# A change to a kernel

A Trainium2 kernel in raw Bass. Each change is traced through the code before it is run; then its result is given, and at the end why.

## The inputs

From the reference program:

~~~python
kernel_name = 'mk_decoder_preln_d2_seqx_r8_149c9f'
~~~

The reference program's inputs, by name, type and shape:

~~~text
x: float32 [32, 128, 128]
ctx_1024: float32 [32, 128, 128]
mask_BxS2_ff1: float32 [32, 128]
L0_attn_w_qkv: float32 [384, 128]
L0_attn_w_out: float32 [128, 128]
L0_attn_b_out: float32 [128]
L0_xattn_Wq: float32 [128, 128]
L0_xattn_bq: float32 [128]
L0_xattn_Wk: float32 [128, 128]
L0_xattn_bk: float32 [128]
L0_xattn_Wv: float32 [128, 128]
L0_xattn_bv: float32 [128]
L0_xattn_Wo: float32 [128, 128]
L0_xattn_bo: float32 [128]
L0_ffn_ln1_w: float32 [128]
L0_ffn_ln1_b: float32 [128]
L0_ffn_q_w: float32 [128, 128]
L0_ffn_q_b: float32 [128]
L0_ffn_k_w: float32 [128, 128]
L0_ffn_k_b: float32 [128]
L0_ffn_v_w: float32 [128, 128]
L0_ffn_v_b: float32 [128]
L0_ffn_o_w: float32 [128, 128]
L0_ffn_o_b: float32 [128]
L0_ffn_ln2_w: float32 [128]
L0_ffn_ln2_b: float32 [128]
L0_ffn_router_w: float32 [128, 16]
L0_ffn_fc1_w: float32 [16, 128, 512]
L0_ffn_fc1_b: float32 [16, 512]
L0_ffn_fc2_w: float32 [16, 512, 128]
L0_ffn_fc2_b: float32 [16, 128]
L1_attn_Wq: float32 [128, 128]
L1_attn_Wk: float32 [128, 128]
L1_attn_Wv: float32 [128, 128]
L1_attn_Wo: float32 [128, 128]
L1_xattn_Wq: float32 [128, 128]
L1_xattn_bq: float32 [128]
L1_xattn_Wk: float32 [128, 128]
L1_xattn_bk: float32 [128]
L1_xattn_Wv: float32 [128, 128]
L1_xattn_bv: float32 [128]
L1_xattn_Wo: float32 [128, 128]
L1_xattn_bo: float32 [128]
L1_ffn_Wg: float32 [8, 128]
L1_ffn_W1: float32 [8, 512, 128]
L1_ffn_b1: float32 [8, 512]
L1_ffn_W2: float32 [8, 128, 512]
L1_ffn_b2: float32 [8, 128]
~~~

## The kernel

This version passes the check below. Parts that the changes do not touch are left out, as marked.

~~~python
from contextlib import ExitStack
import numpy as np
import concourse.bass as bass
from concourse import mybir
F32 = mybir.dt.float32
BF16 = mybir.dt.bfloat16
I32 = mybir.dt.int32
U32 = mybir.dt.uint32
ALU = mybir.AluOpType
ACT = mybir.ActivationFunctionType
X_AXIS = mybir.AxisListType.X
B, S, D, H, HD = 32, 128, 128, 16, 8
T = B * S
GROUPS, PER = 4, 4
HALF = 8
# ... lines 16 to 19 left out
F = 512
# ... lines 21 to 32 left out
COL_BQ, COL_BK, COL_BV = 0, 5, 10
COL_LN1W, COL_LN1B, COL_LN2W, COL_LN2B, COL_ONE, COL_ZERO = 15, 16, 17, 18, 19, 20
NCOL = 21
W_SWQ, W_SWK, NW = 20, 21, 22
# ... lines 37 to 44 left out
LOGITS, TOP, CHOICE, PLACES = slice(0, 16), slice(16, 24), slice(24, 26), slice(26, 28)
HALF_ROWS = [slice(0, 64), slice(64, 128)]
# ... lines 47 to 53 stand in the diff
    with ExitStack() as ctx:
        def sb(name, shape, dt=F32):
            return ctx.enter_context(nc.sbuf_tensor(name, shape, dt))
        def sem(name):
            return ctx.enter_context(nc.semaphore(name))
        x_all = sb("x_all", [128, B, D])
        h_all = sb("h_all", [128, B, D])
        weights = sb("weights", [128, NW, 128])
        cols = sb("cols", [128, NCOL])
        out_bias = sb("out_bias", [128, 5, D])
        router = sb("router", [128, 2, 16])
        ident = sb("ident", [128, 128])
        ident_bf = sb("ident_bf", [128, 128], BF16)
# ... lines 67 to 72 stand in the diff
        lower_bf = sb("lower_bf", [128, 128], BF16)
        stats = sb("stats", [128, 2, 6])
# ... lines 75 to 84 left out
        qT = sb("qT", [128, 2, S])
# ... lines 86 to 89 left out
        q_rows = sb("q_rows", [128, 2, 2, HALF, S])
# ... lines 91 to 93 left out
        negmax = sb("negmax", [128, 2, H])
        negmaxT = sb("negmaxT", [H, 2, S])
        probs = sb("probs", [128, 2, H, S])
        masks_f32 = probs[:, 0].rearrange("p h s -> p (h s)")
        o_sb = sb("o_sb", [128, 2, 4, S])
        rden = sb("rden", [128, 2, H])
        att = sb("att", [128, 2, D])
        attT = sb("attT", [128, 2, S])
        bank = [ctx.enter_context(nc.psum_tensor(f"bank{i}", [128, 512], F32)) for i in range(8)]
        rowmax_bank, score_bank, o_bank, ot_bank, kv_bank, misc_bank = (
            bank[0:2], bank[2:4], bank[4], bank[5], bank[6], bank[7])
# ... lines 105 to 112 stand in the diff
        r_rstd = sb("r_rstd", [128, 2])
        r_x = sb("r_x", [128, 2, D])
        r_xT = sb("r_xT", [128, 2, S])
# ... lines 116 to 148 left out
        shift_in = [sem(f"shift_in{p}") for p in range(2)]
        pack1_in_sem = [sem(f"pack1_in{p}") for p in range(2)]
        pack2_in_sem = [sem(f"pack2_in{p}") for p in range(2)]
        tile_in_sem = [sem(f"tile_in{p}") for p in range(2)]
        stored = [sem(f"stored{p}") for p in range(2)]
# ... lines 154 to 160 stand in the diff
         r_xT_done, r_logit_ps, r_logit_done, r_top_done, r_topi_done, r_choice_done, r_onehot_done,
         r_count_ps, r_place_done, r_carry_done, r_placed_done, r_sum_done, r_dest_done, r_kept, sent_done,
# ... lines 163 to 169 stand in the diff
            "r_xT_done r_logit_ps r_logit_done r_top_done r_topi_done r_choice_done r_onehot_done "
            "r_count_ps r_place_done r_carry_done r_placed_done r_sum_done r_dest_done r_kept sent_done "
# ... lines 172 to 212 left out
        def after(eng, semaphore, count):
            if not (isinstance(count, int) and count <= 0):
                eng.wait_ge(semaphore, count)
        def apart(eng, *waits):
            for semaphore, count in waits:
                after(eng, semaphore, count)
            eng.sem_inc(carried[eng.engine])
# ... lines 220 to 226 stand in the diff
        @block.sync
        def _(sp):
            def load_x(c):
                sp.dma_start(x_all[:, 8 * c:8 * c + 8, :],
# ... lines 231 to 237 stand in the diff
            sp.dma_start(carry[:, :, 0], carry_in).then_inc(const_in, 16)
            sp.dma_start(masks_f32, masks_in.rearrange("p m c -> p (m c)")).then_inc(const_in, 16)
            for c in range(1, 4):
                load_x(c)
            sp.wait_ge(setup_done, SETUP)
            def attention(segment):
                def body(n_, t, par):
                    n, e, g, p = sequence(segment, n_, t, par, NORM)
                    cn, c, cg, cp = sequence(segment, n_, t, par, ROW_MAX)
                    if e is not None and STAGES[n]["cross"]:
                        after(sp, kv_ps, g - 1)
                        sp.dma_start(ctxT[:, p, :], ctx_in[:, bass.ts(e, S)]).then_inc(ctx_in_sem[p], 16)
                        if STAGES[n]["mask"] == "keys":
                            after(sp, keyrow_done, e - 1)
# ... lines 252 to 257 stand in the diff
                                         negmaxT[HALF * half:HALF * half + HALF, cp, :]).then_inc(shift_in[cp], 16)
                        zeros = hidden[:].rearrange("p a b c -> p (a b c)")
                        if cn == 0:
                            R = MOE[0]["R"]
                            ends = xin[0].rearrange("(e h p r) d -> e h p (r d)", h=REGION[0] // R, p=128, r=R // 128)
                            sp.dma_start(ends[bass.ds(c // 2, 1), cp * (REGION[0] // R - 1)]
                                         .rearrange("e p w -> (e p) w"), zeros[:, 0:R]).then_inc(zero_in, 16)
                        elif cn == 1:
                            parts = xin[1].rearrange("(c p r) d -> c p (r d)", c=B, r=10)
                            sp.dma_start(parts[bass.ds(c, 1)].rearrange("c p w -> (c p) w"),
                                         zeros[0:parts.shape[1], 0:10 * D]).then_inc(zero_in, 16)
# ... lines 269 to 271 left out
                R, blocks, base = m["R"], m["R"] // 128, sum(x["tiles"] for x in MOE[:l])
# ... lines 273 to 333 left out
        def _(pe):
            def mm(dst, lhsT, rhs, first=True, last=True):
                return pe.matmul(dst, lhsT, rhs, start=first, stop=last)
            def warm_up(n):
                if n:
                    pe.wait_ge(mix_done, 1)
                for _ in range(WARM_UP):
                    mm(kv_bank[:], ident_bf[:], ones_bf[:])
            half = lambda gr: slice(64 * (gr // 2), 64 * (gr // 2) + 64)
            heads_of = lambda gr: slice(PER * (gr % 2), PER * (gr % 2) + PER)
            mask_of = lambda st: {"window": (0, 1), "causal": (2, 3)}.get(st["mask"], (None, None))
            def row_scores(n, b, g, p, gr):
# ... lines 346 to 351 stand in the diff
                    ins = mm(dst[:], ident_bf[:], masks[:, mask_of(st)[0], :], first=False)
                elif st["mask"] == "keys":
                    ins = mm(dst[:], ones_bf[:, 0:128],
                             keyrow_bf[:, p, :].unsqueeze(1).to_broadcast([128, PER, S]), first=False)
                ins.then_inc(rowmax_ps, 1)
            def key_scores(n, b, g, p, gr):
                st, dst = STAGES[n], score_bank[gr % 2]
# ... lines 359 to 364 stand in the diff
                if st["mask"] in ("window", "causal"):
                    ins = mm(dst[:], ident_bf[:], masks[:, mask_of(st)[1], :], first=False)
                elif st["mask"] == "keys":
                    ins = mm(dst[:], keyrow_bf[:, p, :], ones_bf[:], first=False)
                ins.then_inc(score_ps, 1)
            def attention(segment):
                def body(n_, t, par):
                    an, a, ag, ap = sequence(segment, n_, t, par, PROJECT)
                    cn, c, cg, cp = sequence(segment, n_, t, par, ROW_MAX)
                    kn, k, kg, kp = sequence(segment, n_, t, par, KEYS)
                    fn, f, fg, fp = sequence(segment, n_, t, par, FINISH)
                    un, u, ug, up = router_item(segment, n_, t, par, ROUTER)
# ... lines 377 to 386 stand in the diff
                        for j in range(4):
# ... lines 388 to 400 stand in the diff
                        if w is not None:
                            after(pe, r_logit_done, wg + 1)
                            after(pe, r_carry_done, wg)
                        pe.transpose(ot_bank[:, RX_COLS], r_x[:, up, :], ident[:]).then_inc(r_xT_ps, 1)
# ... lines 405 to 417 stand in the diff
                            after(pe, attT_done, fg + 1)
                        mm(ot_bank[:, LOGIT_COLS], r_xT[:, up, :], router[:, layer_of[un], :]).then_inc(r_logit_ps, 1)
                    if w is not None:
# ... lines 421 to 423 left out
                        both, counts, totals = onehot[:, wp].rearrange("p k e -> p (k e)"), COUNT_COLS, TOTAL_COLS
# ... lines 425 to 427 left out
                        else:
                            for k_ in range(2):
                                at = counts.start + 16 * k_
                                mm(ot_bank[:, at:at + 16], lower_bf[:], onehot[:, wp, k_, :], last=not k_)
                                if k_:
                                    mm(ot_bank[:, at:at + 16], ones_bf[:, 0:128], onehot[:, wp, 0, :], first=False)
                            for k_ in range(2):
                                at = totals.start + 16 * k_
# ... lines 436 to 453 stand in the diff
                        src = ctxT if st["cross"] else xT
                        if st["cross"]:
                            pe.wait_ge(ctx_in_sem[ap], (a // 2 + (16 * cross + 1)) * 16)
                        after(pe, xT_done, ag + 1)
                        after(pe, k_done, ag)
                        after(pe, v_done, ag)
                        mm(kv_bank[:, K_COLS], wts(1), src[:, ap, :])
                        if st["rope"]:
                            mm(kv_bank[:, KSW_COLS], weights[:, W_SWK, :], src[:, ap, :])
                        mm(kv_bank[:, V_COLS], src[:, ap, :], wts(2)).then_inc(kv_ps, 1)
# ... lines 464 to 477 left out
            def experts(l):
                m = MOE[l]
                R, blocks, base = m["R"], m["R"] // 128, sum(x["tiles"] for x in MOE[:l])
                pe.wait_ge(resid_done, B * (2 * l + 3))
                pe.wait_ge(max_done, 4 * B * (2 * l + 3))
# ... lines 483 to 523 left out
        def _(act):
            col = lambda i: cols[:, i:i + 1]
            def attention(segment):
# ... lines 527 to 532 left out
                def body(n_, t, par):
# ... lines 534 to 536 left out
                    un, u, ug, up = router_item(segment, n_, t, par, ROUTER)
# ... lines 538 to 540 left out
                    if f is not None:
                        after(act, attT_ps, fg + 1)
                        after(act, y_ps, fg - 1)
                        act.activation(attT[:, fp, :], ot_bank[:, ATT_COLS], ACT.Identity,
                                       bias=col(COL_BV + fn)).then_inc(attT_done, 1)
                    if u is not None:
                        after(act, r_xT_ps, ug + 1)
                        after(act, r_logit_ps, ug - 1)
                        if un == 2:
                            ins = act.activation(r_xT[:, up, :], ot_bank[:, RX_COLS], ACT.Identity,
                                                 bias=col(COL_LN2B), scale=col(COL_LN2W))
                        else:
                            ins = act.activation(r_xT[:, up, :], ot_bank[:, RX_COLS], ACT.Copy)
                        ins.then_inc(r_xT_done, 1)
                    if k is not None:
                        exponential(kg, kp, 2)
                    if a is not None:
                        after(act, xT_ps, ag + 1)
                        after(act, kv_ps, ag - 1)
                        if STAGES[an]["inner"]:
                            ins = act.activation(xT[:, ap, :], misc_bank[:, XT_COLS], ACT.Identity,
                                                 bias=col(COL_LN1B), scale=col(COL_LN1W))
# ... lines 563 to 565 left out
                    if k is not None:
                        exponential(kg, kp, 3)
                    if a is not None:
                        rope_ = STAGES[an]["rope"]
                        after(act, kv_ps, ag + 1)
                        if rope_:
                            after(act, k_done, ag - 1)
                            act.activation(raw[:, ap, 2:4, :],
# ... lines 574 to 580 stand in the diff
                        else:
                            after(act, k_masked_done, ag - 1)
                            after(act, score_ps, 4 * ag - 4)
                            act.activation(kT[:, ap, :], kv_bank[:, K_COLS], ACT.Identity,
                                           bias=col(COL_BK + an)).then_inc(k_done, 1)
                            after(act, q_ps, ag + 1)
# ... lines 587 to 592 stand in the diff
                            ins.then_inc(k_rows_done, 1)
                    if k is not None:
                        after(act, pv_ps, kg + 1)
                        after(act, oT_ps, kg - 1)
                        act.activation(o_sb[:, kp].rearrange("p j q -> p (j q)"), o_bank[:], ACT.Copy) \
                            .then_inc(o_done, 1)
                    if a is not None:
                        after(act, pv_ps, ag - 1)
                        act.activation(v_aug[:, ap, :, 0:HD],
# ... lines 602 to 608 stand in the diff
                            after(act, score_ps, 4 * ag - 4)
                            for half, rows_ in enumerate(HALF_ROWS):
                                ins = act.activation(k_rows[rows_, ap, half, :], kT[rows_, ap, :], ACT.Copy)
                            ins.then_inc(k_rows_done, 1)
# ... lines 613 to 618 left out
            def experts(l):
                m = MOE[l]
                R, base = m["R"], sum(x["tiles"] for x in MOE[:l])
                def body(t, par):
# ... lines 623 to 625 left out
                    if a is not None:
                        g = base + a
                        after(act, fc2_ps, g - 1)
                        for f in range(FCH):
                            after(act, fc1_ps, 4 * g + f + 1)
                            act.activation(hidden[:, p, f, 0:R], bank[f][:, 0:R], ACT.Gelu,
                                           bias=pack1[:, p, F + f:F + f + 1]).then_inc(gelu_done, 1)
                    d, q = item(t, par, 0, m["tiles"])
                    if d is not None:
# ... lines 635 to 637 left out
                        if l == 0:
                            ins = act.activation(rowsT[:, q, 0:R], ot_bank[:, 0:R], ACT.Identity,
                                                 bias=col(COL_LN2B), scale=col(COL_LN2W))
                        else:
                            ins = act.activation(rowsT[:, q, 0:R], ot_bank[:, 0:R], ACT.Copy)
# ... lines 643 to 645 left out
            for l, segment in enumerate(SEGMENTS):
                attention(segment)
                if stop > (2, 5)[l]:
# ... lines 649 to 656 stand in the diff
                ins.then_inc(routed_dve, 1)
                dve.wait_ge(routed_dve, routed[0])
            def attention(segment):
                def body(n_, t, par):
                    mn, m_, mg, mp = sequence(segment, n_, t, par, MIX)
                    en, e, eg, ep = sequence(segment, n_, t, par, NORM)
                    an, a, ag, ap = sequence(segment, n_, t, par, PROJECT)
                    cn, c, cg, cp = sequence(segment, n_, t, par, ROW_MAX)
                    fn, f, fg, fp = sequence(segment, n_, t, par, FINISH)
                    rn, r, rg, rp = router_item(segment, n_, t, par, NORM2)
                    un, u, ug, up = router_item(segment, n_, t, par, ROUTER)
                    wn, w, wg, wp = router_item(segment, n_, t, par, PLACE)
                    def maximum(gr):
                        after(dve, rowmax_ps, 4 * cg + gr + 1)
                        if gr == 0:
                            after(dve, negmaxT_ps, cg - 1)
# ... lines 673 to 678 stand in the diff
                        if en == 0 and isinstance(e, int) and e in (0, 3):
                            for q in range(4) if e else range(1):
# ... lines 681 to 686 left out
                        apart(dve, (aggr_done, eg - 1))
                        dve.bn_stats(stats[:, ep, :], x_all[:, e, :]).then_inc(stats_done, 1)
                    if r is not None:
                        rows_of = h_all if rn == 2 else x_all
# ... lines 691 to 696 stand in the diff
                        after(dve, att_done, fg - 1)
                        dve.reciprocal(rden[:, fp, :].unsqueeze(2), per_head[:, :, HD:HD + 1]).then_inc(rden_done, 1)
                        after(dve, rden_done, fg + 1)
                        after(dve, attT_ps, fg - 1)
                        dve.tensor_tensor(att[:, fp, :].rearrange("p (h d) -> p h d", d=HD),
# ... lines 702 to 709 stand in the diff
                              (xn_done, eg - 1))
                        dve.bn_aggr(meanvar[:, ep, :], stats[:, ep, :]).then_inc(aggr_done, 1)
                    if r is not None:
                        apart(dve, (r_stats_done, rg + 1),
                              (r_vareps_done, rg - 1),
# ... lines 715 to 721 stand in the diff
                        if STAGES[en]["inner"]:
                            after(dve, hidden_kept, e - 1)
                        dve.tensor_scalar(xn[:, ep, :], x_all[:, e, :], meanvar[:, ep, 0:1], rstd[:, ep:ep + 1],
                                          ALU.subtract, ALU.mult).then_inc(xn_done, 1)
                    if r is not None:
                        after(dve, r_rstd_done, rg + 1)
                        after(dve, r_xT_ps, rg - 1)
# ... lines 729 to 742 stand in the diff
                            after(dve, r_count_ps, wg + 1)
                        after(dve, r_kept, ug - 1)
                        dve.tensor_copy(r_row[:, up, LOGITS], ot_bank[:, LOGIT_COLS]).then_inc(r_logit_done, 1)
                    if w is not None:
# ... lines 747 to 753 left out
                        dve.tensor_tensor(carry[:, wl, 1 - wp], per_choice(ot_bank[:, TOTAL_COLS]), carry[:, wl, wp],
                                          ALU.add).then_inc(r_carry_done, 1)
                    if w is not None:
# ... lines 757 to 761 left out
                        for q in range(2):
                            dve.tensor_reduce(r_row[:, wp, PLACES.start + q:PLACES.start + q + 1], placed[:, wp, q],
                                              X_AXIS, ALU.add, negate=bool(wn == 2 and q)).then_inc(r_sum_done, 1)
# ... lines 765 to 771 left out
                    if u is not None:
# ... lines 773 to 784 left out
                        for q in range(2):
                            sign = -1.0 if un == 2 and q else 1.0
                            chosen = r_row[:, up, CHOICE.start + q:CHOICE.start + q + 1]
                            dve.tensor_scalar(onehot[:, up, q, :], iotas[:, 0:16], chosen, sign, ALU.is_equal,
                                              ALU.mult).then_inc(r_onehot_done, 1)
# ... lines 790 to 802 left out
                    if a is not None:
                        if STAGES[an]["mask"] == "keys":
                            dve.wait_ge(key_in_sem[ap], (a // 2 + 1) * 16)
                            after(dve, score_ps, 4 * ag - 4)
                            dve.tensor_scalar(keyrow_bf[0:1, ap, :], keyrow[:, ap, :], BIG / SCALE, -BIG / SCALE,
# ... lines 808 to 837 stand in the diff
                m = MOE[l]
                dve.wait_ge(r_carry_done, B * (l + 1))
                link(dve.scalar_tensor_tensor(out=per_e[:, 0, :], in0=e_row, scalar=-float(REGION[l]),
                                              in1=carry[:, l, 0, 0, :], op0=ALU.mult, op1=ALU.add))
                if l == 0:
                    link(dve.tensor_tensor(second[:], iotas[:, 64:68].unsqueeze(2).to_broadcast([128, 4, 16]),
# ... lines 844 to 846 left out
                    link(dve.tensor_scalar(per_e[:, 1, :], per_e[:, 0, :], float(m["R"]), None, ALU.add))
                    link(dve.tensor_copy(per_ei[:, 0, :], per_e[:, 1, :]))
                    link(dve.tensor_scalar(per_ei[:, 1, :], per_ei[:, 0, :], m["R"].bit_length() - 1, None,
                                           ALU.arith_shift_right))
# ... lines 851 to 862 left out
                    link(dve.scalar_tensor_tensor(out=row, in0=i_tile, scalar=float(m["R"]), in1=row,
                                                  op0=ALU.mult, op1=ALU.add))
                    link(dve.scalar_tensor_tensor(out=row, in0=tile_f[:, 1, :], scalar=-float(m["R"]), in1=row,
                                                  op0=ALU.mult, op1=ALU.add))
# ... lines 867 to 869 left out
                    link(dve.tensor_scalar(per_e[:, 4, :], per_e[:, 4, :], float(m["R"]), None, ALU.mult))
# ... lines 871 to 933 left out
            def experts(l):
                m = MOE[l]
                blocks, base = m["R"] // 128, sum(x["tiles"] for x in MOE[:l])
                def body(t, par):
# ... lines 938 to 954 left out
                    dve.tensor_tensor(rows_out[:, p, 0:blocks, :],
                                      (o_bank, kv_bank)[p][:, 0:128 * blocks].rearrange("p (r d) -> p r d", d=D),
                                      pack2[:, p, F:].unsqueeze(1).to_broadcast([128, blocks, D]),
                                      ALU.add).then_inc(rows_out_done, 1)
# ... lines 959 to 963 left out
            def mix(l, b, p):
                dve.wait_ge(gathered[p], (b // 2 + (16 * l + 1)) * 32)
                dve.scalar_tensor_tensor(out=x_all[:, b, :], in0=moved[:, p, 0, :], scalar=weight[:, 0, bass.ds(b, 1)],
                                         in1=x_all[:, b, :], op0=ALU.mult, op1=ALU.add).then_inc(mix_half, 1)
                dve.wait_ge(mix_half, B * l + b + 1)
                dve.scalar_tensor_tensor(out=x_all[:, b, :], in0=moved[:, p, 1, :], scalar=weight[:, 1, bass.ds(b, 1)],
                                         in1=x_all[:, b, :], op0=ALU.mult, op1=ALU.add).then_inc(mix_done, 1)
# ... lines 971 to 973 left out
            dve.memset(o_bank[:], 0.0).then_inc(setup_done, 1)
            dve.memset(k_rows[:], 0.0).then_inc(k_rows_zero, 1)
            dve.wait_ge(k_rows_zero, 1)
            for half, row in enumerate(MAX_ROW):
                dve.memset(k_rows[row:row + 1, :, half, :], 1.0).then_inc(setup_done, 1)
            dve.memset(ones_e[:], 1.0).then_inc(setup_done, 1)
            dve.wait_ge(const_in, 16 * N_CONST)
            dve.tensor_copy(masks[:].rearrange("p m c -> p (m c)"), masks_f32).then_inc(setup_done, 1)
            dve.tensor_copy(ident_bf[:], ident[:]).then_inc(setup_done, 1)
# ... lines 983 to 999 left out
        def _(pool):
            head_of_row = row_head[:].unsqueeze(2).to_broadcast([128, HALF, S])
            def rsqrt(g, p, variance, to, result, ready, first_done, done, used):
                apart(pool, (ready, g + 1),
                      (done, g - 1))
                pool.tensor_scalar(to[:, p:p + 1], variance[:, p, 1:2], EPS, None, ALU.add).then_inc(first_done, 1)
# ... lines 1006 to 1021 left out
            def attention(segment):
                def body(n_, t, par):
                    en, e, eg, ep = sequence(segment, n_, t, par, NORM)
                    an, a, ag, ap = sequence(segment, n_, t, par, PROJECT)
# ... lines 1026 to 1046 left out
                    if a is not None:
                        if STAGES[an]["rope"]:
# ... lines 1049 to 1053 left out
                            after(pool, k_rows_done, ag - 1)
                            after(pool, k_masked_done, ag - 1)
                            pool.tensor_tensor(kT[:, ap, :], prod[:, ap, 2, :], prod[:, ap, 3, :], ALU.add) \
                                .then_inc(k_done, 1)
                        after(pool, k_done, ag + 1)
# ... lines 1059 to 1064 stand in the diff
                        apart(pool, (r_dest_done, wg + 1),
                              (r_onehot_done, 2 * wg + 2),
                              (r_h_kept, wg + 1))
                        pool.tensor_copy(kept[:, w, :], r_row[:, wp, :]).then_inc(r_kept, 1)
                        first = isinstance(w, int) and w < 2
                        apart(pool, *([] if first and wn == 2 else
# ... lines 1071 to 1087 left out
def constants():
# ... lines 1089 to 1093 left out
    row_head = (p[:, None] % 64) // HD == np.arange(HALF)
    inv_freq = 1.0 / np.float32(10000.0) ** (np.arange(0, HD, 2, dtype=np.float32) / np.float32(HD))
    theta = np.arange(S, dtype=np.float32)[:, None] * inv_freq[None, :].astype(np.float32)
    cos, sin = (np.tile(np.repeat(f(theta), 2, axis=1), (1, H)).T for f in (np.cos, np.sin))
    sign = np.where(p % 2 == 0, -1.0, 1.0)[:, None]
    iotas = np.concatenate([np.tile(np.arange(16), (128, 1)), np.tile(np.arange(48), (128, 1)),
                            np.arange(4)[None, :] * 128 + p[:, None]], 1)
    e = np.arange(16)
# ... lines 1102 to 1108 stand in the diff
    qkv = a["L0_attn_w_qkv"]
# ... lines 1110 to 1112 left out
    swap = np.arange(128) ^ 1
    w += [a["L1_attn_Wq"][:, swap], a["L1_attn_Wk"][:, swap]]
    zero, one = np.zeros(128, np.float32), np.ones(128, np.float32)
    bias = lambda k: [zero, a["L0_xattn_b" + k], a[f"L0_ffn_{k}_b"], zero, a["L1_xattn_b" + k]]
    cols = bias("q") + bias("k") + bias("v") + [a["L0_ffn_ln1_w"], a["L0_ffn_ln1_b"], a["L0_ffn_ln2_w"],
# ... lines 1118 to 1127 left out
    return dict(
        x=a["x"], ctx=a["ctx_1024"].reshape(T, D).T, keymask=a["mask_BxS2_ff1"].reshape(1, T),
        weights=np.stack(w, 1), cols=np.stack(cols, 1), out_bias=np.broadcast_to(np.stack(out_bias), (128, 5, 128)), router=router,
# ... lines 1131 to 1146 left out
~~~

## The check

Each version is built for the chip and then run in the instruction-level simulator with its race detector on. The run must end, and the outputs must be finite and agree with the reference within bounds. A version can fail by a data race, a semaphore race, a deadlock, NaN or inf, wrong values, a read of memory that it has not written, or a refusal by the build. The simulator fills memory that was never written with NaN and refuses most reads of bytes that still belong to an earlier tile.

## Change 1, to the kernel above

~~~diff
--- before.py
+++ after.py
@@ -47,7 +47,7 @@
 MAX_ROW = [64, 32]
 PACK1, PACK2 = F + FCH, F + 128
 def build(nc, x_in, ctx_in, keymask_in, weights_in, cols_in, out_bias_in, router_in, pack0_in, pack1_in,
-          ident_in, masks_in, row_head_in, rope_in, iotas_in, carry_in, lower_in, out, stop=99):
+          ident_in, masks_in, row_head_in, upper_head_in, rope_in, iotas_in, carry_in, lower_in, out, stop=99):
     xin = [nc.dram_tensor(f"expert_in{l}", (ROWS_IN[l], D), F32).ap() for l in range(2)]
     eout = [nc.dram_tensor(f"expert_out{l}", (ROWS_OUT[l], D), F32).ap() for l in range(2)]
     packs = [pack0_in, pack1_in]
@@ -67,6 +67,7 @@
         masks = sb("masks", [128, 4, 512], BF16)
         ones_bf = sb("ones_bf", [128, 512], BF16)
         row_head = sb("row_head", [128, HALF])
+        upper_head = sb("upper_head", [128, HALF])
         rope = sb("rope", [128, 2, 128])
         iotas = sb("iotas", [128, 68])
         lower = sb("lower", [128, 128])
@@ -105,8 +106,8 @@
         XT_COLS, Q_COLS, QSW_COLS = (slice(128 * i, 128 * i + 128) for i in range(3))
         K_COLS, V_COLS, KSW_COLS = (slice(128 * i, 128 * i + 128) for i in range(3))
         ATT_COLS, RX_COLS = slice(0, 128), slice(256, 384)
-        NEGMAX_COLS, LOGIT_COLS, COUNT_COLS, TOTAL_COLS = (slice(128, 256), slice(384, 400), slice(400, 432),
-                                                           slice(432, 464))
+        LOGIT_COLS, COUNT_COLS, TOTAL_COLS = slice(384, 400), slice(400, 432), slice(432, 464)
+        NEGMAX_COLS = slice(0, 128)
         r_stats = sb("r_stats", [128, 2, 6])
         r_meanvar = sb("r_meanvar", [128, 2, 2])
         r_vareps = sb("r_vareps", [128, 2])
@@ -154,7 +155,7 @@
         scattered = [sem(f"scattered{p}") for p in range(2)]
         gathered = [sem(f"gathered{p}") for p in range(2)]
         (stats_done, aggr_done, vareps_done, rstd_done, xn_done, xT_ps, xT_done, q_ps, kv_ps, q_bf_done,
-         q_rows_done, k_done, v_done, k_masked_done, rowmax_ps, max_done, negmaxT_ps, negmaxT_done, k_rows_done,
+         q_rows_done, q_rows1_done, k_done, v_done, k_masked_done, rowmax_ps, max_done, negmaxT_ps, negmaxT_done, k_rows_done,
          score_ps, exp_done, pv_ps, o_done, oT_ps, rden_done, att_done, attT_ps, attT_done, y_ps,
          hidden_kept, h2_done, resid_done, keyrow_done, rawk_done, rawq_done, qprod_done, qT_done,
          kprod_done, biased, r_stats_done, r_aggr_done, r_vareps_done, r_rstd_done, r_x_done, r_h_kept, r_xT_ps,
@@ -163,7 +164,7 @@
          routed_dve, routed_act, index_done, mix_half, mix_done, tile_done, rowsT_ps, rowsT_done,
          fc1_ps, gelu_done, fc2_ps, rows_out_done, written) = (sem(n) for n in (
             "stats_done aggr_done vareps_done rstd_done xn_done xT_ps xT_done q_ps kv_ps q_bf_done "
-            "q_rows_done k_done v_done k_masked_done rowmax_ps max_done negmaxT_ps negmaxT_done k_rows_done "
+            "q_rows_done q_rows1_done k_done v_done k_masked_done rowmax_ps max_done negmaxT_ps negmaxT_done k_rows_done "
             "score_ps exp_done pv_ps o_done oT_ps rden_done att_done attT_ps attT_done y_ps "
             "hidden_kept h2_done resid_done keyrow_done rawk_done rawq_done qprod_done qT_done "
             "kprod_done biased r_stats_done r_aggr_done r_vareps_done r_rstd_done r_x_done r_h_kept r_xT_ps "
@@ -220,7 +221,7 @@
         def start(eng):
             eng.wait_ge(const_in, 16 * N_CONST)
             eng.wait_ge(setup_done, SETUP)
-        N_CONST, SETUP = 11, 14
+        N_CONST, SETUP = 12, 14
         layer_of = {2: 0, 4: 1}
         SEGMENTS = [x for x in ([n for n in seg if n < stop] for seg in ((0, 1, 2), (3, 4))) if x]
         block = ctx.enter_context(nc.Block())
@@ -231,7 +232,7 @@
                              x_in[8 * c:8 * c + 8].rearrange("b t d -> t b d")).then_inc(x_in_sem[c], 16)
             load_x(0)
             for dst, src in ((ident, ident_in), (weights, weights_in), (cols, cols_in), (out_bias, out_bias_in),
-                             (row_head, row_head_in), (rope, rope_in),
+                             (row_head, row_head_in), (upper_head, upper_head_in), (rope, rope_in),
                              (router, router_in), (iotas, iotas_in),
                              (lower, lower_in)):
                 sp.dma_start(dst[:], src).then_inc(const_in, 16)
@@ -252,6 +253,7 @@
                             sp.dma_start(keyrow[:, p, :], keymask_in[:, bass.ts(e, S)]).then_inc(key_in_sem[p], 16)
                     if c is not None:
                         after(sp, negmaxT_done, cg + 1)
+                        after(sp, q_rows1_done, cg + 1)
                         after(sp, score_ps, 4 * cg - 4)
                         for half in range(2):
                             sp.dma_start(q_rows[MAX_ROW[half]:MAX_ROW[half] + 1, cp, half],
@@ -346,6 +348,7 @@
                 st, dst, part, heads = STAGES[n], rowmax_bank[gr % 2], half(gr), heads_of(gr)
                 apart(pe, *([(k_masked_done, g + 1), (q_bf_done, g + 1)] if gr == 0 else []),
                       *([(keyrow_done, b + 1)] if gr == 0 and st["mask"] == "keys" else []),
+                      *([(negmaxT_done, g)] if gr == 1 else []),
                       (max_done, 4 * g + gr - 1))
                 ins = mm(dst[:], q_bf[part, p, :], k_masked[part, p, heads, :], last=st["mask"] is None)
                 if st["mask"] in ("window", "causal"):
@@ -359,6 +362,7 @@
                 if gr == 0:
                     after(pe, k_rows_done, g + 1)
                     after(pe, q_rows_done, g + 1)
+                    after(pe, q_rows1_done, g + 1)
                     after(pe, shift_in[p], (b // 2 + (B // 2 * n + 1)) * 32)
                 after(pe, exp_done, 4 * g + gr - 1)
                 ins = mm(dst[:], k_rows[:, p, gr // 2, :], q_rows[:, p, gr // 2, heads_of(gr), :], last=st["mask"] is None)
@@ -377,10 +381,14 @@
                     wn, w, wg, wp = router_item(segment, n_, t, par, PLACE)
                     if k is not None:
                         key_scores(kn, k, kg, kp, 0)
+                    if c is not None:
+                        row_scores(cn, c, cg, cp, 0)
+                        row_scores(cn, c, cg, cp, 1)
+                    if k is not None:
+                        key_scores(kn, k, kg, kp, 1)
                     if f is not None:
                         after(pe, o_done, fg + 1)
                         after(pe, attT_done, fg)
-                        after(pe, negmaxT_done, fg + 1 + (k is not None))
                         if w is not None:
                             after(pe, r_logit_done, wg + 1)
                             after(pe, r_carry_done, wg)
@@ -388,13 +396,10 @@
                             ins = pe.transpose(ot_bank[:, 128 * j:128 * j + 128], o_sb[:, fp, j, :], ident[:])
                         ins.then_inc(oT_ps, 1)
                     if c is not None:
-                        row_scores(cn, c, cg, cp, 0)
-                        row_scores(cn, c, cg, cp, 1)
-                    if k is not None:
-                        key_scores(kn, k, kg, kp, 1)
-                    if c is not None:
                         row_scores(cn, c, cg, cp, 2)
                         row_scores(cn, c, cg, cp, 3)
+                    if k is not None:
+                        key_scores(kn, k, kg, kp, 2)
                     if u is not None:
                         after(pe, r_x_done, ug + 1)
                         after(pe, att_done, fg + 1 if f is not None else B * (un + 1))
@@ -405,13 +410,19 @@
                     if f is not None:
                         after(pe, att_done, fg + 1)
                         pe.transpose(ot_bank[:, ATT_COLS], att[:, fp, :], ident[:]).then_inc(attT_ps, 1)
-                    if k is not None:
-                        key_scores(kn, k, kg, kp, 2)
                     if a is not None:
                         after(pe, xn_done, ag + 1)
                         after(pe, q_bf_done, ag)
-                        after(pe, q_rows_done, ag)
+                        after(pe, qT_done, ag)
                         pe.transpose(misc_bank[:, XT_COLS], xn[:, ap, :], ident[:]).then_inc(xT_ps, 1)
+                    if c is not None:
+                        after(pe, max_done, 4 * cg + 4)
+                        pe.transpose(rowmax_bank[1][0:H, NEGMAX_COLS], negmax[:, cp], ident[:]).then_inc(negmaxT_ps, 1)
+                    if f is not None:
+                        after(pe, attT_done, fg + 1)
+                        mm(o_bank[:, 0:D], attT[:, fp, :], weights[:, 4 * fn + 3, :]).then_inc(y_ps, 1)
+                    if k is not None:
+                        key_scores(kn, k, kg, kp, 3)
                     if u is not None:
                         after(pe, r_xT_done, ug + 1)
                         if f is not None:
@@ -436,18 +447,6 @@
                                 mm(ot_bank[:, at:at + 16], ones_bf[:, 0:128], onehot[:, wp, 0, :], last=False)
                                 ins = mm(ot_bank[:, at:at + 16], ones_bf[:, 0:128], onehot[:, wp, 1, :], first=False)
                         ins.then_inc(r_count_ps, 1)
-                    if c is not None:
-                        after(pe, max_done, 4 * cg + 4)
-                        after(pe, attT_done, cg - 1)
-                        if u is not None:
-                            after(pe, r_xT_done, ug + 1)
-                        pe.transpose(ot_bank[0:H, NEGMAX_COLS], negmax[:, cp],
-                                     ident[:]).then_inc(negmaxT_ps, 1)
-                    if f is not None:
-                        after(pe, attT_done, fg + 1)
-                        mm(o_bank[:, 0:D], attT[:, fp, :], weights[:, 4 * fn + 3, :]).then_inc(y_ps, 1)
-                    if k is not None:
-                        key_scores(kn, k, kg, kp, 3)
                     if a is not None:
                         st, wts = STAGES[an], (lambda i: weights[:, 4 * an + i, :])
                         cross = sum(x["cross"] for x in STAGES[:an])
@@ -574,7 +573,7 @@
                                            kv_bank[:].rearrange("p (j s) -> p j s", s=S)[:, 0:3:2, :],
                                            ACT.Copy).then_inc(rawk_done, 1)
                             after(act, q_ps, ag + 1)
-                            after(act, q_rows_done, ag - 1)
+                            after(act, qprod_done, a - 1)
                             act.activation(raw[:, ap, 0:2, :],
                                            misc_bank[:].rearrange("p (j s) -> p j s", s=S)[:, 1:3, :],
                                            ACT.Copy).then_inc(rawq_done, 1)
@@ -587,6 +586,10 @@
                             after(act, rowmax_ps, 4 * ag - 4)
                             act.activation(q_bf[:, ap, :], misc_bank[:, Q_COLS], ACT.Identity,
                                            bias=col(COL_BQ + an)).then_inc(q_bf_done, 1)
+                            after(act, q_rows_done, ag - 1)
+                            after(act, q_rows1_done, ag - 1)
+                            act.activation(qT[:, ap, :], misc_bank[:, Q_COLS], ACT.Identity,
+                                           bias=col(COL_BQ + an)).then_inc(qT_done, 1)
                             for half, rows_ in enumerate(HALF_ROWS):
                                 ins = act.activation(k_rows[rows_, ap, half, :], kv_bank[rows_, K_COLS],
                                                      ACT.Identity, bias=cols[rows_, COL_BK + an:COL_BK + an + 1])
@@ -602,7 +605,7 @@
                                        kv_bank[:, V_COLS].rearrange("p (h d) -> p h d", d=HD), ACT.Copy) \
                             .then_inc(v_done, 1)
                         if rope_:
-                            after(act, qT_done, a + 1)
+                            after(act, qT_done, ag + 1)
                             after(act, rowmax_ps, 4 * ag - 4)
                             act.activation(q_bf[:, ap, :], qT[:, ap, :], ACT.Copy).then_inc(q_bf_done, 1)
                             after(act, k_done, ag + 1)
@@ -649,8 +652,6 @@
                     experts(l)
         @block.vector
         def _(dve):
-            half_seqs = [64, HALF, S]
-            head_of_row = lambda rows_: row_head[rows_, :].unsqueeze(2).to_broadcast(half_seqs)
             routed = [0]
             def link(ins):
                 routed[0] += 1
@@ -673,6 +674,8 @@
                         dve.tensor_reduce(negmax[:, cp, PER * gr:PER * gr + PER],
                                           rowmax_bank[gr % 2][:].rearrange("p (h k) -> p h k", k=S),
                                           X_AXIS, ALU.max, negate=True).then_inc(max_done, 1)
+                    if c is not None:
+                        maximum(0)
                     if mn == 3 and m_ is not None:
                         fetch(0, m_, mp)
                     if e is not None:
@@ -691,6 +694,8 @@
                         apart(dve, (resid_done, B * rn + r + 1),
                               (r_aggr_done, rg - 1))
                         dve.bn_stats(r_stats[:, rp, :], rows_of[:, r, :]).then_inc(r_stats_done, 1)
+                    if c is not None:
+                        maximum(1)
                     if f is not None:
                         per_head = ot_bank[:].rearrange("p (h c) -> p h c", c=32)
                         after(dve, oT_ps, fg + 1)
@@ -702,8 +707,6 @@
                                           per_head[:, :, 0:HD],
                                           rden[:, fp, :].unsqueeze(2).to_broadcast([128, H, HD]),
                                           ALU.mult).then_inc(att_done, 1)
-                    if c is not None:
-                        maximum(0)
                     if e is not None:
                         apart(dve, (stats_done, eg + 1),
                               (vareps_done, eg - 1),
@@ -715,7 +718,13 @@
                               (r_x_done, rg - 1))
                         dve.bn_aggr(r_meanvar[:, rp, :], r_stats[:, rp, :]).then_inc(r_aggr_done, 1)
                     if c is not None:
-                        maximum(1)
+                        maximum(2)
+                        maximum(3)
+                    if c is not None:
+                        after(dve, negmaxT_ps, cg + 1)
+                        if not (cn == 0 and isinstance(c, int) and c < 2):
+                            dve.wait_ge(shift_in[cp], (c // 2 + B // 2 * cn) * 32)
+                        dve.tensor_copy(negmaxT[:, cp, :], rowmax_bank[1][0:H, NEGMAX_COLS]).then_inc(negmaxT_done, 1)
                     if e is not None:
                         after(dve, rstd_done, eg + 1)
                         after(dve, xT_ps, eg - 1)
@@ -729,14 +738,6 @@
                         after(dve, r_h_kept, rg - 1)
                         dve.tensor_scalar(r_x[:, rp, :], rows_of[:, r, :], r_meanvar[:, rp, 0:1],
                                           r_rstd[:, rp:rp + 1], ALU.subtract, ALU.mult).then_inc(r_x_done, 1)
-                    if c is not None:
-                        maximum(2)
-                        maximum(3)
-                    if c is not None:
-                        after(dve, negmaxT_ps, cg + 1)
-                        if not (cn == 0 and isinstance(c, int) and c < 2):
-                            dve.wait_ge(shift_in[cp], (c // 2 + B // 2 * cn) * 32)
-                        dve.tensor_copy(negmaxT[:, cp, :], ot_bank[0:H, NEGMAX_COLS]).then_inc(negmaxT_done, 1)
                     if u is not None:
                         after(dve, r_logit_ps, ug + 1)
                         if w is not None:
@@ -808,30 +809,19 @@
                                               ALU.mult, ALU.add).then_inc(keyrow_done, 1)
                         if STAGES[an]["rope"]:
                             after(dve, rawq_done, a + 1)
-                            after(dve, qT_done, a - 1)
+                            after(dve, qT_done, ag - 1)
                             dve.tensor_tensor(prod[:, ap, 0:2, :], raw[:, ap, 0:2, :], rope[:], ALU.mult) \
                                 .then_inc(qprod_done, 1)
                             after(dve, qprod_done, a + 1)
                             after(dve, q_bf_done, ag - 1)
+                            after(dve, q_rows1_done, ag - 1)
                             dve.tensor_tensor(qT[:, ap, :], prod[:, ap, 0, :], prod[:, ap, 1, :], ALU.add) \
                                 .then_inc(qT_done, 1)
-                            after(dve, qT_done, a + 1)
-                            after(dve, score_ps, 4 * ag - 4)
-                            for half, rows_ in enumerate(HALF_ROWS):
-                                ins = dve.tensor_tensor(q_rows[rows_, ap, half],
-                                                        qT[rows_, ap, :].unsqueeze(1).to_broadcast(half_seqs),
-                                                        head_of_row(rows_), ALU.mult)
-                            ins.then_inc(q_rows_done, 1)
-                        else:
-                            after(dve, q_bf_done, ag + 1)
-                            after(dve, score_ps, 4 * ag - 4)
-                            for half, rows_ in enumerate(HALF_ROWS):
-                                ins = dve.scalar_tensor_tensor(
-                                    out=q_rows[rows_, ap, half],
-                                    in0=misc_bank[rows_, Q_COLS].unsqueeze(1).to_broadcast(half_seqs),
-                                    scalar=cols[rows_, COL_BQ + an:COL_BQ + an + 1], in1=head_of_row(rows_),
-                                    op0=ALU.add, op1=ALU.mult)
-                            ins.then_inc(q_rows_done, 1)
+                        after(dve, qT_done, ag + 1)
+                        after(dve, score_ps, 4 * ag - 4)
+                        dve.tensor_tensor(q_rows[0:64, ap, 0], qT[0:64, ap, :].unsqueeze(1).to_broadcast([64, HALF, S]),
+                                          row_head[0:64, :].unsqueeze(2).to_broadcast([64, HALF, S]),
+                                          ALU.mult).then_inc(q_rows_done, 1)
                 sequences(dve, segment, body)
             e_row = iotas[:, 0:16]
             def tiles(l):
@@ -1059,6 +1049,11 @@
                         after(pool, rowmax_ps, 4 * ag - 4)
                         pool.tensor_tensor(k_masked[:, ap], kT[:, ap, :].unsqueeze(1).to_broadcast([128, HALF, S]),
                                            head_of_row, ALU.mult).then_inc(k_masked_done, 1)
+                        after(pool, score_ps, 4 * ag - 4)
+                        pool.wait_ge(qT_done, ag + 1)
+                        pool.tensor_tensor(q_rows[:, ap, 1], qT[:, ap, :].unsqueeze(1).to_broadcast([128, HALF, S]),
+                                           upper_head[:].unsqueeze(2).to_broadcast([128, HALF, S]),
+                                           ALU.mult).then_inc(q_rows1_done, 1)
                     if w is not None:
                         if isinstance(w, int) and w == 0 and wn == 2:
                             pool.wait_ge(zero_in, 16 * N_ZERO)
@@ -1102,7 +1097,7 @@
     carry = np.tile(np.array([[e * REGION[0] - 1, (e + 1) * REGION[0]], [e * REGION[1] - 1] * 2]), (128, 1, 1, 1))
     f32 = lambda a: np.ascontiguousarray(a, np.float32)
     return dict(ident=f32(np.eye(128)), masks=f32(masks),
-                row_head=f32(row_head), rope=f32(np.stack([cos, sin * sign], 1)), iotas=f32(iotas),
+                row_head=f32(row_head), upper_head=f32(row_head * (p[:, None] >= 64)), rope=f32(np.stack([cos, sin * sign], 1)), iotas=f32(iotas),
                 carry=f32(carry), lower=f32(p[:, None] <= p[None, :]))
 def layout(inputs):
     a = {k: np.asarray(v) for k, v in inputs.items()}
~~~

### Trace

**1. Hunks in order.**
- `build` gains `upper_head_in`; SBUF `upper_head` [128, 8] is added; `N_CONST` goes from 11 to 12; `constants()` gains the array.
- `NEGMAX_COLS` becomes 0:128 and moves from `ot_bank` (bank 5) to `rowmax_bank[1]` (bank 1).
- Semaphore `q_rows1_done` is new.
- SP: the `q_rows` max-row DMA also waits for `q_rows1_done`.
- PE: `row_scores` gr 1 waits `negmaxT_done, g`; `key_scores` gr 0 waits `q_rows1_done`; row scores, key scores, negmax transpose and `y` matmul move up; the xT transpose waits `qT_done, ag`.
- ACT: non-rope stages write `qT` and increment `qT_done`; rope waits are recounted.
- DVE: the maxima and the `negmaxT` copy move earlier, before `xn` and `r_x`; `q_rows` shrinks to half 0, partitions 0:64.
- Pool: writes `q_rows[:, ap, 1]` on all 128 partitions.

**2. Constants.** The loop has ident, weights, cols, out_bias, row_head, upper_head, rope, router, iotas, lower: ten. Carry and masks make 12, and `16 * N_CONST` is 192. The parameter order around `row_head, upper_head, rope` matches the order of the `constants()` dict. The calling code is left out. `upper_head` adds 32 bytes per partition.

**3. Does Pool destroy the max row of half 1?** `MAX_ROW = [64, 32]`, so half 1 keeps its shift at partition 32. Pool writes partitions 0 to 127, and `upper_head` is 0 below 64, so row 32 becomes 0. The DMA must follow: SP has `after(sp, q_rows1_done, cg + 1)`. In reverse, Pool's write for item g must follow the DMA and matmuls of item g-2. PE waits `shift_in` before its scores, and Pool waits `score_ps, 4 * ag - 4`, every score through item g-2. For g=2 that is 4, all of item 0. Closed both ways. Half 0 is written by DVE on 0:64 and by the DMA on row 64, so those do not meet.

**4. Are the half 1 products the same?** Rows 64:127 get `qT * row_head`, as before. Rows 0:63 other than 32 are zero, and `k_rows` is zeroed there too. `qT` holds q plus bias, which the old `scalar_tensor_tensor` formed from `misc_bank`. Values agree.

**5. Lifetime of `qT`.** The ACT write waits `q_rows_done, ag - 1` and `q_rows1_done, ag - 1`: both readers of item ag-2, which shares the parity slot. The DVE rope write waits `q_bf_done, ag - 1` and `q_rows1_done, ag - 1`, for the ACT and Pool readers. DVE's reader waits `qT_done, ag + 1`, as does Pool's.

Could two incrementers confuse `qT_done`? In rope stages ACT waits `qT_done, ag + 1` for `q_bf`, so its first non-rope increment follows DVE's last. Into rope, DVE waits ACT's `rawq_done`, and ACT issues that after its earlier items. Every item now counts once, so changing `a + 1` to `ag + 1` is consistent.

**6. `misc_bank` after losing the DVE reader.** PE used to wait `q_rows_done, ag`; it now waits `q_bf_done, ag` and `qT_done, ag`. In non-rope stages these cover both ACT reads of `Q_COLS`. In rope stages `qT_done` follows `qprod_done`, which follows `rawq_done`. The raw slot is guarded by `after(act, qprod_done, a - 1)`: DVE's read of item a-2.

**7. Bank 1 reuse.** The transpose writes `rowmax_bank[1][0:H, 0:128]` after `max_done, 4 * cg + 4`, so DVE has read gr 3. DVE copies after `negmaxT_ps, cg + 1`. The next PE write to bank 1 is gr 1 of the next item, with `(negmaxT_done, g)`; for g=1 this is one copy. gr 3 comes later on the same queue. The next matmul group starts with `first=True`, which the Trainium skill's PSUM page says clears the written bits of that bank and quadrant, so the transposed values are not accumulated upon. Experts reuse `bank[f]`, but PE has by then waited for `shift_in`, which the SP DMA raises after `negmaxT_done`. No PE write meets the copy.

**8. `ot_bank` after removing waits.** The dropped waits are `negmaxT_done, fg + 1 + ...`, plus `attT_done, cg - 1` and `r_xT_done` around the transpose. Negmax no longer lives there. The o transpose keeps `attT_done, fg`, `r_logit_done` and `r_carry_done`. The logits matmul keeps `r_xT_done, ug + 1` and `attT_done, fg + 1`. ACT takes attT first, after `attT_ps`, so its RX read does not overlap the attT transpose. The `y` write to `o_bank` still follows `o_done, fg + 1` and `attT_done, fg + 1`.

**9. Can the new order deadlock?** The old `negmaxT_done` count gives k = f+1, and PE's order gives c = k+1 and a = c+1.
- PE: gr 1 needs `negmaxT` of the previous item. gr 2 and gr 3 need maxima 0 and 1, and DVE issues both before its `oT_ps` wait. PE issues the o transpose before gr 2, so DVE reaches maxima 2 and 3.
- `key_scores` 2 and 3 need exponentials 0 and 1. ACT's lines before attT are left out.
- DVE's `negmaxT` copy waits `negmaxT_ps`. Ahead of that transpose PE waits `xn_done, ag + 1` and `r_x_done, ug + 1`. DVE now issues `xn` for e and `r_x` for r after the copy. Is e the same item as a, or r the same as u? If so this is a cycle. The offsets NORM, PROJECT, NORM2 and ROUTER are left out. They are separate items with separate names, and SP loads context at NORM for use at PROJECT, which fits e = a+1. With that offset, `xn` of a was issued one trip earlier and the copy is free. The printed lines do not establish a cycle.

**10. Pool's new waits.** `score_ps, 4 * ag - 4` needs `key_scores` 3 of item a-2, now earlier in PE's trip than the projection. `qT_done, ag + 1` needs ACT or DVE in the same trip. Their printed waits on Pool there are for older items (`q_rows1_done, ag - 1`, `r_kept, ug - 1`), so there is no loop. Pool touches only SBUF, and `qT` and `upper_head` broadcasts are ordinary `tensor_tensor` inputs.

**11. Weighing.** Every new buffer edge closes on a printed wait. The riskiest access is Pool's full-height write across row 32, closed by SP's `after(sp, q_rows1_done, cg + 1)` and Pool's `score_ps` wait. The remaining doubt is the unseen stage offsets behind step 9, where a deadlock would arise if NORM met PROJECT in one trip. The forecast is a pass.

Verdict before the run: it passes the check (chance of passing: 77 in 100).

### Result

The version passed the check.

## Why change 1 passed

A near version failed with a data race:

~~~text
RaceCondition: Serialization hazard (Pool instruction with Q7 core 4 reading SBUF partitions 64-79 then Pool instruction with Q7 core 0 reading SBUF partitions 64-79): the earlier instruction completes at semaphore $122 >= 32 and engine Pool has only waited for $122 >= 0 when the current instruction issues; two Q7 cores both reading, or both writing, the same 16 SBUF partitions at the same time can corrupt data and hang the Pool engine (seen on trn2 hardware). Make the Pool engine wait for the earlier instruction's completion before it issues the current one.
Earlier instruction:
[cut]
~~~

From that version to this one (the hunks that bear on the fault; 3 others are left out):

~~~diff
--- before.py
+++ after.py
@@ -68,4 +68,5 @@
         ones_bf = sb("ones_bf", [128, 512], BF16)
         row_head = sb("row_head", [128, HALF])
+        upper_head = sb("upper_head", [128, HALF])
         rope = sb("rope", [128, 2, 128])
         iotas = sb("iotas", [128, 68])
@@ -253,4 +254,5 @@
                     if c is not None:
                         after(sp, negmaxT_done, cg + 1)
+                        after(sp, q_rows1_done, cg + 1)
                         after(sp, score_ps, 4 * cg - 4)
                         for half in range(2):
@@ -1048,12 +1050,9 @@
                         pool.tensor_tensor(k_masked[:, ap], kT[:, ap, :].unsqueeze(1).to_broadcast([128, HALF, S]),
                                            head_of_row, ALU.mult).then_inc(k_masked_done, 1)
-                        pool.wait_ge(k_masked_done, ag + 1)
                         after(pool, score_ps, 4 * ag - 4)
                         pool.wait_ge(qT_done, ag + 1)
-                        pool.tensor_tensor(q_rows[64:128, ap, 1],
-                                           qT[64:128, ap, :].unsqueeze(1).to_broadcast([64, HALF, S]),
-                                           row_head[64:128, :].unsqueeze(2).to_broadcast([64, HALF, S]),
+                        pool.tensor_tensor(q_rows[:, ap, 1], qT[:, ap, :].unsqueeze(1).to_broadcast([128, HALF, S]),
+                                           upper_head[:].unsqueeze(2).to_broadcast([128, HALF, S]),
                                            ALU.mult).then_inc(q_rows1_done, 1)
-                        apart(pool, (q_rows1_done, ag + 1))
                     if w is not None:
                         if isinstance(w, int) and w == 0 and wn == 2:
@@ -1099,5 +1098,5 @@
     f32 = lambda a: np.ascontiguousarray(a, np.float32)
     return dict(ident=f32(np.eye(128)), masks=f32(masks),
-                row_head=f32(row_head), rope=f32(np.stack([cos, sin * sign], 1)), iotas=f32(iotas),
+                row_head=f32(row_head), upper_head=f32(row_head * (p[:, None] >= 64)), rope=f32(np.stack([cos, sin * sign], 1)), iotas=f32(iotas),
                 carry=f32(carry), lower=f32(p[:, None] <= p[None, :]))
 def layout(inputs):
~~~

The easiest place to break was Pool's write of half 1. A Pool compute instruction counts its Q7 cores from the operand's start partition. The near version's inputs `qT[64:128, ap, :]` and `row_head[64:128, :]` therefore had core 0 reading partitions 64-79, where an instruction starting at 0 uses core 4. The Trainium skill's page "GPSIMD Engine Reference" adds that one Pool instruction does not hold back the next across cores.

The pair is not named. The earlier instruction is unlikely to be the `k_masked` product, since that version had `pool.wait_ge(k_masked_done, ag + 1)` while the message says Pool had waited only for `$122 >= 0`. Likely it is another full-height Pool instruction, one whose completion Pool had not waited for by then.

This version writes `pool.tensor_tensor(q_rows[:, ap, 1], ...`, with output and inputs all starting at 0, so every core stays on its own 16 partitions. That is why both the `k_masked_done` wait and `apart(pool, (q_rows1_done, ag + 1))` could go.

The full height has a price: it writes zero over partition 32, half 1's max row. SP's `after(sp, q_rows1_done, cg + 1)` makes the shift DMA land afterwards, and Pool's `score_ps, 4 * ag - 4` keeps the slot's next write behind its readers.

On a chip. No chip run of this version is shown, and a pass in the simulator leaves that open.

The trace in hindsight. The forecast was right. Step 3 decided the row 32 question, and its counts hold. Step 10 closed the Pool operands as "ordinary `tensor_tensor` inputs" without asking which Q7 core serves which partitions, the very hazard the near version met.

Step 10 is also false in "Their printed waits on Pool there are for older items". In rope stages ACT has `after(act, k_done, ag + 1)`, a same-item wait that Pool's kT add meets. No loop follows, because Pool issues that add before its `qT_done` wait.

Step 9 rested on left-out stage offsets; the result settles that no cycle arises in the simulated run.

To carry over. When a Pool compute instruction is added or its partition range changed, check whether its start partition matches that of every earlier Pool instruction, or whether a completion wait separates them. If it is widened to full height, check what else lives in the newly written rows and that its writer waits.
